# A change to a kernel

A Trainium2 kernel in raw Bass. Each change is traced through the code before it is run; then its result is given, and at the end why.

## The kernel

This version passes the check below. Parts that the changes do not touch are left out, as marked.

~~~python
from contextlib import ExitStack
import concourse.bass as bass
from concourse import mybir
F32 = mybir.dt.float32
BF16 = mybir.dt.bfloat16
I32 = mybir.dt.int32
ALU = mybir.AluOpType
ACT = mybir.ActivationFunctionType
AX = mybir.AxisListType
P = 128
EPS = 1e-5
NEG_BIG = -1.0e38
CH = 16
ZCOLS = 1024
SUB = 2
STEPS = 8
TILES = STEPS * SUB
TOK1 = 256
# ... lines 19 to 24 stand in the diff
FAR_SRC = 64 * P
class Shapes:
    def __init__(self, x, src, gat_W, w1, w2):
        self.N, self.D = x.shape
        self.E = src.shape[0]
        self.H = gat_W.shape[1]
        self.HD = gat_W.shape[2]
        self.NT = -(-self.N // P)
# ... lines 33 to 38 left out
        self.W = self.H * self.HW + 1
        self.G1 = (2 * self.N + self.NX1 * (TOK1 - 1)) // TOK1
# ... lines 41 to 43 left out
        self.BG = -(-(self.BLOCKS + 1) // P)
        self.PARTS = -(-self.E // P)
        self.PG = -(-self.PARTS // P)
        self.BATCH = -(-(self.BLOCKS + self.NT) // STEPS)
# ... lines 48 to 54 left out
class Core:
    def __init__(self, nc, ctx):
        self.nc, self.ctx = nc, ctx
        self.used = []
    def sem(self, name):
        self.used.append(self.nc.alloc_semaphore(name))
        return self.used[-1]
# ... lines 62 to 65 left out
    def sems(self, name, n):
        return [self.sem(f"{name}_{j}") for j in range(n)]
    def sb(self, ctx, name, shape, dt=F32):
        return ctx.enter_context(self.nc.sbuf_tensor(name, shape, dt))
    def ps(self, ctx, name, shape, dt=F32):
        return ctx.enter_context(self.nc.psum_tensor(name, shape, dt))
    def dram(self, name, shape, dt=F32):
        return self.nc.dram_tensor(name, shape, dt, kind="Internal").ap()
class Chain:
    def __init__(self, eng, sem, start=0):
        self.eng, self.sem, self.n = eng, sem, start
# ... lines 77 to 79 left out
    def link(self, ins):
        self.mark(ins)
        self.eng.wait_ge(self.sem, self.n)
    def join(self):
        self.eng.wait_ge(self.sem, self.n)
class RoundTable:
    def __init__(self, nc, engine, row, depth, lag, top):
        self.nc, self.engine, self.row, self.depth, self.lag, self.top = nc, engine, row, depth, lag, top
# ... lines 88 to 97 left out
def staged(eng, steps, stages, depth, tables=()):
    def tick(i, j):
        for s, stage in stages:
            back, slot = (0, j - s) if j >= s else (1, j - s + depth)
            if not isinstance(i, int):
                stage(i - back, slot, i * depth + (j - s), False)
            elif 0 <= i * depth + j - s < steps:
                stage(i - back, slot, i * depth + j - s, i == back)
    def fetch(i):
        for table in tables:
            table.fetch(i)
    rounds = steps // depth
    for i in range(2):
        fetch(i)
        for j in range(depth):
            tick(i, j)
    with eng.Fori(2, rounds) as i:
        fetch(i)
        for j in range(depth):
            tick(i, j)
    if any(lag for lag, _ in stages):
        fetch(rounds)
    for j in range(max(lag for lag, _ in stages)):
        tick(rounds, j)
def rows_of(dram, S):
    full = dram[0:(S.NT - 1) * P, :].rearrange("(i p) d -> p i d", p=P)
    tail = dram[(S.NT - 1) * P:S.N, :]
    return full, tail
def setup(k, S, ins, C, pj):
    nc = k.nc
    ld = k.sem("weights_loaded")
    io = k.sem("iota_written")
# ... lines 130 to 203 left out
def project_nodes(k, S, C, tag, x_res, rhs, n_out, out_sb, xn_all=None, affine=None, zeroed=(), xn_rows=None, final=None):
# ... lines 205 to 217 left out
    with ExitStack() as ctx:
        zf = k.sb(ctx, f"{tag}_slot_zeros", [P, ZCOLS]) if zeroed else None
        st = k.sb(ctx, f"{tag}_stats", [P, GROUP, 6])
# ... lines 221 to 227 left out
        po = k.ps(ctx, f"{tag}_po", [P, 2, 512])
# ... lines 229 to 353 left out
class Projection:
    FIRST = 4
    def __init__(self, k, S, C, T, ctx, x, x_dram):
        self.nc, self.S, self.C, self.T, self.x, self.x_dram = k.nc, S, C, T, x, x_dram
# ... lines 358 to 369 left out
        self.st = k.sb(ctx, "x_stats", [P, S.NT, 6])
# ... lines 371 to 374 left out
        S = self.S
# ... lines 376 to 378 left out
        self.rest = k.sb(ctx, "terms_rest", [P, GROUP, S.H])
        self.pt = k.ps(ctx, "x_T_ps", [P, 2, 512])
        self.po = k.ps(ctx, "gat_products_ps", [P, 2, 512])
    def pad(self, pool):
        pool.memset(self.x[:, self.S.NT - 1, :], 0.0).then_inc(self.xl, 1)
    def load(self, act):
        S = self.S
        act.wait_ge(self.xl, 1)
        full, tail = rows_of(self.x_dram, S)
        for g in range(S.NT // GROUP):
            hi = min((g + 1) * GROUP, S.NT - 1)
            act.dma_start(self.x[:, g * GROUP:hi, :], full[:, g * GROUP:hi, :]).then_inc(self.xl, 16)
        act.dma_start(self.x[0:S.TAIL, S.NT - 1, :], tail).then_inc(self.xl, 16)
    def half(self, n):
        cut = self.FIRST * GROUP
        return (0, cut) if n == 0 else (cut, self.S.NT)
    def statistics(self, dve, n):
        lo, hi = self.half(n)
# ... lines 397 to 401 left out
        dve.nop(nofuse=True)
        for t in range(lo, hi):
            dve.bn_aggr(self.mv[:, t, :], self.st[:, t, :]).then_inc(self.ls, 1)
    def root(self, act, n):
        lo, hi = self.half(n)
        act.wait_ge(self.ls, 2 * hi)
        self.nc.scalar.activation(self.sd[:, lo:hi], self.mv[:, lo:hi, 1], ACT.Sqrt, bias=self.C.eps[:, 0:1]).then_inc(self.rt, 1)
    def scales(self, dve, n):
        lo, hi = self.half(n)
        dve.wait_ge(self.rt, n + 1)
        dve.reciprocal(self.rs[:, lo:hi], self.sd[:, lo:hi]).then_inc(self.rc, 1)
# ... lines 413 to 438 left out
    def copy(self, act, g):
# ... lines 440 to 445 left out
        for t in range(first, first + GROUP):
# ... lines 447 to 449 left out
            self.nc.scalar.copy(self.pr[:, t, :], self.po[:, t % 2, 0:self.n_out]).then_inc(self.ev, 1)
    def terms(self, dve, g):
        S = self.S
# ... lines 453 to 459 left out
        dve.memset(self.pr[:, at, S.W - 1:S.W], 1.0).then_inc(self.tm, 1)
# ... lines 461 to 463 left out
    def store(self, sp, g):
        S = self.S
        a, b = g * GROUP, (g + 1) * GROUP
        sp.wait_ge(self.tm, g + 1)
        sp.dma_start(self.T.h[a * P:b * P, :].rearrange("(i p) d -> p i d", p=P), self.pr[:, a:b, 0:S.W]).then_inc(self.hs, 16)
    def stored(self, sp):
        sp.wait_ge(self.hs, 16 * (self.S.NT // GROUP))
def edge_lists(k, S, ins, T, pj):
    nc = k.nc
    BG = S.BG
    full = S.E // (BLK * P)
    rest = S.BLOCKS - 1 - full * P
    tail = S.E - (S.BLOCKS - 1) * BLK
    assert full == BG - 1 and 0 < rest < P - 1 and 0 < tail < BLK
    pd = k.sem("edge_pads_written")
    ld = k.sem("edge_lists_loaded")
    ch = k.sem("edge_lists_chain")
    st = k.sem("edge_lists_stored")
    with ExitStack() as ctx:
# ... lines 483 to 485 left out
        low = k.sb(ctx, "src_low", [P, BG, BLK])
        val = k.sb(ctx, "edge_code", [P, BG, BLK])
        sf = k.sb(ctx, "src_float", [P, BG, BLK])
        df = k.sb(ctx, "dst_float", [P, BG, BLK])
        fs = k.sb(ctx, "starts_flag", [P, BG, BLK])
# ... lines 491 to 496 stand in the diff
        own = slice(1, 1 + BLK)
        def cells(first, pitch, parts, groups):
            return bass.AP(tensor=dst.tensor, offset=first, ap=[[pitch, parts], [P * BLK, groups], [1, 1]])
        @block.gpsimd
        def _(pool):
# ... lines 502 to 507 stand in the diff
            (si[0:rest, full, :], src[at:at + rest * BLK].rearrange("(p e) -> p e", e=BLK)),
            (di[0:rest, full, own], dst[at:at + rest * BLK].rearrange("(p e) -> p e", e=BLK)),
            (si[rest:rest + 1, full, 0:tail], src[S.E - tail:S.E].rearrange("(p e) -> p e", p=1)),
            (di[rest:rest + 1, full, 1:1 + tail], dst[S.E - tail:S.E].rearrange("(p e) -> p e", p=1)),
            (di[1:P, 0:full, 0:1], cells(BLK - 1, BLK, P - 1, full)),
# ... lines 513 to 518 left out
        def _(sp):
            sp.wait_ge(pd, 3)
            for out, data in loads:
                sp.dma_start(out, data, allow_slow_non_contiguous=True).then_inc(ld, 16)
            def rows(dram, a):
# ... lines 524 to 539 stand in the diff
            def flat(t):
                return t[:, :, :].rearrange("p g e -> p (g e)")
            dve.wait_ge(pd, 3)
            dve.wait_ge(ld, 16 * len(loads))
# ... lines 544 to 561 left out
        def _(act):
            pj.root(act, 0)
# ... lines 564 to 576 stand in the diff
        self.cr = k.sem("codes_local")
# ... lines 578 to 599 stand in the diff
        def put(n, s, row, sem):
            sp.wait_ge(self.tc, n + 1)
            sp.nop(nofuse=True)
            sp.dma_start(self.T.codes[bass.ds(s, 1), :, :].rearrange("a p c -> p (a c)"), row).then_inc(sem, 16)
# ... lines 604 to 608 left out
    def stored(self, sp):
        for m in range(2):
            sp.wait_ge(self.cs[m], 16 * (self.S.G1 // 2))
        sp.wait_ge(self.xs, 16 * self.rest)
    def gather(self, pool, t):
        def take(s, out, sem):
            pool.indirect_dma_start(
                out=out.rearrange("p a e -> p (a e)"), out_offset=None, in_=self.T.gnn[:, :],
                in_offset=bass.IndirectOffsetOnAxis(ap=self.C.vpart[:, s:s + 1], axis=0)).then_inc(sem, 16)
        if t >= 2:
            pool.wait_ge(self.tp, self.order(t - 2) + 1)
# ... lines 620 to 644 stand in the diff
            for x in self.rest_at(t):
                s = self.S.G1 + x
                dve.wait_ge(self.xg, 16 * self.rest)
# ... lines 648 to 660 stand in the diff
            if not isinstance(n, int) or n >= 1:
                pe.wait_ge(self.tc, n)
            for a in range(2):
# ... lines 664 to 672 stand in the diff
        return stage
    def copy(self, act):
        def stage(i, b, t, first):
            act.wait_ge(self.tp, self.order(t) + 1)
            if not isinstance(t, int) or t >= 2:
                act.wait_ge(self.cs[b], i * 16)
            self.nc.scalar.copy(self.row[:, b, :], self.pt[:, 0:2 * P]).then_inc(self.tc, 1)
            for x in self.rest_at(t):
# ... lines 681 to 694 stand in the diff
    PB, PG, W = S.PARTS, S.PG, S.NT
    ld = k.sem("block_ends_loaded")
    ul = k.sem("part_ends_loaded")
    pd = k.sem("part_pads_written")
    zr = k.sem("zeros_written")
    ch = k.sem("tables_chain")
    io = k.sem("tables_iota")
# ... lines 702 to 714 left out
    sg = k.sems("step_rows_gathered", SG)
# ... lines 716 to 720 left out
    with ExitStack() as ctx:
# ... lines 722 to 736 left out
        sb = k.sb(ctx, "step_block", [P, SG])
# ... lines 738 to 746 left out
        pc = k.sb(ctx, "part_units_summed", [P, PG])
# ... lines 748 to 762 left out
        half = -(-NB // 2)
# ... lines 764 to 766 left out
        def ends_of(first, n, out):
            rows, rest = n // PG, n % PG
            lo = -(-max(-first, 0) // P)
# ... lines 770 to 837 left out
        def _(dve):
# ... lines 839 to 915 left out
            dve.nop(nofuse=True).then_inc(bi, 1)
# ... lines 917 to 929 left out
        def _(pe):
            pj.multiply(pe, 0)
            pe.wait_ge(ut, 1)
            pe.matmul(pg[:, A_OFF:A_OFF + 1], C.upper[:, :], pc[:, PG - 1:PG], start=True, stop=True).then_inc(uo, 1)
            pe.wait_ge(rr, 1)
            for n in range(4):
# ... lines 936 to 938 left out
                pe.matmul(pw[:, n % 2, 0:hi - lo], C.ones[0:1, :], row[:, a, lo:hi], start=True, stop=True).then_inc(bp, 1)
# ... lines 940 to 949 left out
            steps = us_r[:, :, :].rearrange("p s c -> p (s c)")
# ... lines 951 to 953 left out
            pe.matmul(pg[:, A_COL:A_COL + 2 * NQ], C.ones[:, :], steps, start=True, stop=True).then_inc(uc, 1)
# ... lines 955 to 971 left out
def gat_edges(k, S, C, T, acc):
    nc = k.nc
    H, HD, HW, W, NT = S.H, S.HD, S.HW, S.W, S.NT
    NB = S.BATCH
    RING = 4
    FEATS = W - 1
    TH = TILES * H
    PIECES = 3
# ... lines 980 to 985 stand in the diff
    li = k.sems("gat_sources_loaded", RING)
    lg = k.sems("gat_flags_loaded", RING)
    lt = k.sems("gat_targets_loaded", 2)
    ga = k.sems("gat_rows_gathered", RING)
# ... lines 990 to 1004 left out
    ex = k.sem("gat_numerators_ready")
    ms = k.sem("gat_messages_ready")
    rp = k.sem("gat_rescale_ready")
    rs = k.sem("gat_window_rescaled")
# ... lines 1009 to 1014 stand in the diff
        fl = k.sb(ctx, "gat_flags", [TH, RING, 2, P])
        lst = k.sb(ctx, "gat_least", [H, RING, 2, TILES])
        loc = k.sb(ctx, "gat_targets", [P, 2, TILES * P], BF16)
        g = k.sb(ctx, "gat_rows", [P, RING, TILES, W])
        oT = k.sb(ctx, "gat_onehot_T", [P, TILES, P], BF16)
# ... lines 1020 to 1031 left out
        car = k.sb(ctx, "gat_carries", [TH, 2])
        junk = k.sb(ctx, "gat_junk", [TH, 2, TILES])
        u = k.sb(ctx, "gat_src_terms", [P, TH])
        v = k.sb(ctx, "gat_dst_terms", [P, TILES, H])
# ... lines 1036 to 1041 stand in the diff
        pV = k.ps(ctx, "gat_dst_terms_ps", [P, TILES, PIECES, H])
        pH = k.ps(ctx, "gat_small_ps", [P, 512])
        po = k.ps(ctx, "gat_sum_ps", [P, BANKS, 512])
        block = ctx.enter_context(nc.Block())
        A_TOT, A_CAR, A_PREV, A_RES = 0, 2 * TILES, 4 * TILES, 4 * TILES + H
        def until(eng, sem, value):
            if not isinstance(value, int) or value > 0:
                eng.wait_ge(sem, value)
# ... lines 1050 to 1063 left out
        def _(sp):
            sp.dma_start(tab[:, :], T.window.rearrange("(b k) -> b k", b=1)).then_inc(wt, 16)
            def turn(n):
                sp.wait_ge(ot, n + 1)
                sp.nop(nofuse=True)
                until(sp, oc, n)
                sp.nop(nofuse=True)
                sp.dma_start_transpose(ob[:, :, :], oT[:, :, :].rearrange("p t e -> p (t e)")).then_inc(tr, 16)
            def slot(n, i, a):
                b = a % RING
# ... lines 1074 to 1079 stand in the diff
                sp.dma_start(idx[:, b, :], C.sources[:, :, :, :].rearrange("p j k t -> p (j k t)")[:, bass.ds(n * TILES, TILES)]).then_inc(li[b], 16)
                if a >= RING:
                    sp.wait_ge(mx, n - (RING - 1))
                    sp.nop(nofuse=True)
# ... lines 1084 to 1086 left out
                sp.dma_start(lst[:, b, :, :], T.least[:, bass.ds(n * TILES, TILES)].partition_broadcast(H)).then_inc(lg[b], 16)
# ... lines 1088 to 1094 left out
        def _(pool):
            pool.iota(sel_i[:, :], pattern=[[H, TILES]], base=0, channel_multiplier=-1).then_inc(io, 1)
            def slot(n, i, a):
# ... lines 1098 to 1100 left out
                if a >= RING:
                    pool.wait_ge(sc, n * STEPS - STEPS * (RING - 1))
                    pool.nop(nofuse=True)
                for t in range(TILES):
                    pool.indirect_dma_start(
                        out=g[:, b, t, :], out_offset=None, in_=T.h[:, :],
                        in_offset=bass.IndirectOffsetOnAxis(ap=idx[:, b, t:t + 1], axis=0)).then_inc(ga[b], 16)
            rounds(pool, slot, 0)
        @block.scalar
        def _(act):
            act.wait_ge(cn, 7)
            def src_terms(k, i, a):
                b = a % RING
                act.wait_ge(ga[b], i * (16 * TILES) + 16 * TILES)
                nc.scalar.copy(u[:, :].rearrange("p (t h) -> p t h", h=H),
                               g[:, b, :, 0:FEATS].rearrange("p t (h c) -> p t h c", c=HW)[:, :, :, HD]).then_inc(us, 1)
            def numerators(k, a):
# ... lines 1118 to 1122 left out
                nc.scalar.activation(f[:, a % 2, :], q[0:1, TH:TH + H], ACT.Exp).then_inc(ex, 1)
# ... lines 1124 to 1131 left out
            def onehots(n, a):
                b = a % RING
                if a >= RING:
                    act.wait_ge(sc, n * STEPS - STEPS * (RING - 1))
                act.wait_ge(tr, n * 16 + 16)
                nc.scalar.copy(o[:, b, :, :], ob[:, :, :]).then_inc(oc, 1)
# ... lines 1138 to 1147 left out
        def _(dve):
            dve.wait_ge(io, 1)
            dve.tensor_copy(run[:, 0, 0:TILES], sel_i[:, :]).then_inc(cn, 1)
            dve.memset(cb[:, :, :, :], NEG_BIG).then_inc(cn, 1)
            dve.memset(z[:, :], 0.0).then_inc(cn, 1)
# ... lines 1153 to 1158 stand in the diff
            dve.tensor_scalar(run[:, 1, 0:TILES], run[:, 0, 0:TILES], -float(H), None, ALU.is_gt).then_inc(cn, 1)
            dve.wait_ge(cn, 9)
            dve.tensor_tensor(tsel[:, :], tsel[:, :], run[:, 1, 0:TILES], ALU.mult).then_inc(cn, 1)
            dve.wait_ge(cn, 10)
            dve.tensor_reduce(esel[:, :], C.ident[:, :].rearrange("p (t h) -> p h t", h=H), AX.X, ALU.add).then_inc(cn, 1)
            dve.wait_ge(wt, 16)
# ... lines 1165 to 1170 stand in the diff
                dve.wait_ge(xt, k + 1)
                dve.tensor_tensor_scan(run[:, 0, :], fl[:, b, 0, :], pX, NEG_BIG, ALU.add, ALU.max).then_inc(ch, 1)
# ... lines 1173 to 1201 left out
            def exponents(k, a):
# ... lines 1203 to 1206 left out
                dve.tensor_tensor(z[:, 0:TH], u[:, :], v[:, :, :].rearrange("p t h -> p (t h)"), ALU.add).then_inc(ch, 1)
                dve.tensor_tensor(z[:, TH:2 * TH], pM, v[:, :, :].rearrange("p t h -> p (t h)"), ALU.add).then_inc(ch, 1)
                dve.tensor_tensor(z[0:1, 2 * TH:], pH[0:1, A_PREV:A_PREV + H], v[0:1, 0, :], ALU.add).then_inc(ch, 1)
# ... lines 1210 to 1215 left out
                dve.tensor_tensor(q[0:1, TH:], z[0:1, 2 * TH:], z[0:1, TH:TH + H], ALU.subtract).then_inc(eq, 1)
# ... lines 1217 to 1232 left out
            def add(j, s, w):
                dve.wait_ge(sc, j * STEPS + (s + 1))
                if s:
# ... lines 1236 to 1241 stand in the diff
                h = STEPS // 2
                if now and tail:
                    w = windows(mybir.EngineType.DVE, (n - 3) * STEPS + h, STEPS)
                elif now:
# ... lines 1246 to 1251 stand in the diff
                    for s in (h, h + 1):
                        add(n - 3, s, w[s - h])
                if now:
# ... lines 1255 to 1272 left out
                    exponents(n - 1, a - 1)
                if now:
                    for s in (2, 3):
                        add(n - 2, s, w[h + s])
            rounds(dve, slot, 3)
        @block.tensor
        def _(pe):
            pe.wait_ge(cn, 11)
            pe.transpose(pXM[0:H, 0, :], esel[:, :], C.ident[:, :]).then_inc(cn, 1)
            pe.wait_ge(cn, 13)
# ... lines 1283 to 1310 left out
            def scatter(j, a, s):
# ... lines 1312 to 1315 left out
                    pe.wait_ge(oc, j + 1)
                until(pe, ad, j * STEPS + (s + 1 - BANKS))
# ... lines 1318 to 1323 stand in the diff
                until(pe, vr, n)
                for t in range(TILES):
                    last = pe.matmul(pV[:, t, :, :].rearrange("p s h -> p (s h)"), oT[:, t, :],
                                     C.adst[:, bass.ds(w[t // SUB], 1), :].rearrange("p a h -> p (a h)"),
                                     start=True, stop=True)
                last.then_inc(pv, 1)
            def slot(n, i, a):
                chain, now, tail = 1 <= a <= NB, 2 <= a <= NB + 1, 3 <= a <= NB + 2
                h = STEPS // 2
                if a < NB:
                    w = windows(mybir.EngineType.PE, n * STEPS, STEPS)
                if now:
                    factors(n - 2, a - 2)
                if chain:
                    turn_terms(n - 1)
                if tail:
                    for s in (h + 2, h + 3):
                        scatter(n - 3, a - 3, s)
                if chain:
                    move_totals(n - 1)
                if now:
# ... lines 1345 to 1358 left out
class AttentionRows:
    def __init__(self, k, S, C, T, ctx, acc, x_res, xn, x_dram):
        self.nc, self.S, self.C, self.acc, self.x_res, self.xn, self.x_dram = k.nc, S, C, acc, x_res, xn, x_dram
        self.y1 = T.y1
        self.groups = S.NT // GROUP
        self.feats = S.W - 1
        self.pm = k.sem("residual_pad_clear")
        self.xl = k.sems("residual_x_loaded", self.groups)
# ... lines 1367 to 1375 left out
    def load(self, sp):
        full, tail = rows_of(self.x_dram, self.S)
        sp.wait_ge(self.pm, 1)
        for g in range(self.groups):
            a, b = g * GROUP, min((g + 1) * GROUP, self.S.NT - 1)
            sp.dma_start(self.xn[:, a:b, :], full[:, a:b, :]).then_inc(self.xl[g], 16)
        sp.dma_start(self.xn[0:self.S.TAIL, self.S.NT - 1, :], tail).then_inc(self.xl[self.groups - 1], 16)
        sp.wait_ge(self.zm, 1)
        self.filled = zero_fill(sp, [self.y1[0:2 * self.S.ROWS, :], *self.more], self.zf, self.zs)
    def loaded(self, sp):
        sp.wait_ge(self.zs, self.filled)
    def turn(self, pe, g):
        pass
    def add(self, pool):
        S = self.S
        pool.memset(self.xn[:, S.NT - 1, :], 0.0).then_inc(self.pm, 1)
        pool.memset(self.zf[:, :], 0.0).then_inc(self.zm, 1)
        for g in range(self.groups):
            pool.wait_ge(self.ym, g + 1)
            y = self.y[:, g % 2, :, :]
            pool.tensor_tensor(y, y, self.C.gat_bias[:, :].unsqueeze(1).to_broadcast([P, GROUP, S.D]), ALU.add).then_inc(self.yb, 1)
    def divide(self, dve, g):
        S = self.S
# ... lines 1399 to 1408 left out
        dve.tensor_tensor(self.y[:, g % 2, :, :].rearrange("p n (h d) -> p n h d", h=S.H), heads[:, at, :, 0:S.HD],
                          self.den[:, at, :].unsqueeze(3).to_broadcast([P, GROUP, S.H, S.HD]), ALU.mult).then_inc(self.ym, 1)
    def make(self, dve, g):
# ... lines 1412 to 1417 left out
        dve.wait_ge(self.xl[g], 32 if g == self.groups - 1 else 16)
# ... lines 1419 to 1421 left out
def rows_and_logits(k, S, C, tag, front, x_res, rhs, n_out, logits, xn, xn_rows, affine):
    nc = k.nc
    NG = S.NT // GROUP
# ... lines 1425 to 1433 left out
    with ExitStack() as ctx:
        st = k.sb(ctx, f"{tag}_stats", [P, S.NT, 6])
# ... lines 1436 to 1440 left out
        po = k.ps(ctx, f"{tag}_po", [P, 2, 512])
# ... lines 1442 to 1480 left out
        def _(act):
# ... lines 1482 to 1488 left out
            def turned(t):
                act.wait_ge(tp, t + 1)
                data = pt[:, t % 2, 0:2 * P].rearrange("p (c n) -> p c n", c=2)
# ... lines 1492 to 1542 left out
def combine_and_split(k, S, C, T, weight, rows, x_res, z, zb3):
    nc = k.nc
    NG, W = S.NT // GROUP, S.D
# ... lines 1546 to 1559 left out
    pc = k.sem("pieces_copied")
# ... lines 1561 to 1563 left out
    with ExitStack() as ctx:
        deg = k.sb(ctx, "degree_root", [P, 2, S.NT])
        y = k.sb(ctx, "mid_taken", [P, 2, 2, GROUP, W])
        st = k.sb(ctx, "mid_stats", [P, GROUP, 6])
# ... lines 1568 to 1575 left out
        po = k.ps(ctx, "mid_products_ps", [P, 2, 512])
# ... lines 1577 to 1582 left out
        def _(sp):
            def load(g):
                if g >= 2:
                    sp.wait_ge(xa, 2 * (g - 1))
                for n in range(2):
                    own = rows[n * S.ROWS:(n + 1) * S.ROWS, :].rearrange("(i p) d -> p i d", p=P)
                    sp.dma_start(y[:, g % 2, n, :, :], own[:, at(g), :]).then_inc(gt[g], 16)
# ... lines 1590 to 1608 left out
        def _(act):
# ... lines 1610 to 1622 left out
            def products(g):
                turned(g * GROUP)
                for t in tiles(g):
# ... lines 1626 to 1628 left out
                    for a in range(2):
                        half = slice(a * P, (a + 1) * P)
                        last = nc.scalar.activation(z[:, t, half], po[:, t % 2, half], ACT.Copy, scale=C.dinv[:, a, t:t + 1])
                    last.then_inc(ev, 1)
            def piece(g, n):
                if n:
                    act.wait_ge(rr, 2 * g + n)
                    data = r[:, :, :]
                else:
# ... lines 1638 to 1640 left out
                    data = z[:, at(g), :]
# ... lines 1642 to 1661 left out
        def _(dve):
# ... lines 1663 to 1686 left out
            def residual(g):
                steps = 2 * GROUP + 1
                dve.wait_ge(ev, (g + 1) * GROUP)
                for t in tiles(g):
                    for a in range(2):
                        half = slice(a * P, (a + 1) * P)
# ... lines 1693 to 1697 left out
            def rest(g, n):
# ... lines 1699 to 1702 left out
                data = z[:, at(g), :] if n == 1 else r[:, :, :]
# ... lines 1704 to 1739 left out
def gnn_dense(k, S, C, T, z, x_res, zb3, acc):
    nc = k.nc
    NT, NQ, NC = S.NT, S.SUPER, CHUNKS
    SLOTS = 4
# ... lines 1744 to 1747 left out
    HITS = 2
    PAIRS = CHUNK * DUO // HITS
    PARTS = 2 * NT // GROUP
# ... lines 1751 to 1759 left out
    io = k.sem("dense_iota")
    cl = k.sems("codes_loaded", SLOTS)
# ... lines 1762 to 1772 left out
    with ExitStack() as ctx:
# ... lines 1774 to 1786 left out
        py = k.ps(ctx, "back_ps", [P, 2, 512])
# ... lines 1788 to 1790 left out
        def until(eng, sem, value):
            if not isinstance(value, int) or value > 0:
                eng.wait_ge(sem, value)
# ... lines 1794 to 1806 left out
        def _(sp):
            def load(q):
                if q >= SLOTS:
                    sp.wait_ge(oh, NC // DUO * (q - SLOTS + 1))
                sp.dma_start(ct[:, q % SLOTS, :, :].rearrange("p a u -> p (a u)"), T.codes[q, :, :])\
                  .then_inc(cl[q % SLOTS], 16)
            def turn(q):
                sp.wait_ge(ae, NC * (q + 1))
                if q:
                    sp.wait_ge(te, 16 * q)
                if q >= SLOTS:
                    sp.wait_ge(yf, PARTS * ((q - SLOTS) // 2 + 1))
                sp.dma_start_transpose(AV[:, q % SLOTS, :].rearrange("p (h n) -> p h n", h=NT),
                                       AT[:, q % 2, :, :].rearrange("p h v -> p (h v)")).then_inc(te, 16)
# ... lines 1821 to 1837 left out
        def _(dve):
# ... lines 1839 to 1844 left out
            def onehots(q, r, k, c):
                n = c // DUO % SLOTS
                if c == 0:
                    dve.wait_ge(cl[k % SLOTS], r * 16 + 16)
                until(dve, bu, q * NC + (c + DUO - DUO * SLOTS))
                at = slice(CHUNK * c, CHUNK * (c + DUO))
                for out, w, a in ((ol, P, 1), (oj, NT, 0)):
                    shape = [P, PAIRS, w, HITS]
                    last = dve.tensor_tensor(out[:, n, :, :, :],
                                             ct[:, k % SLOTS, a, at].rearrange("p (u t) -> p u t", t=HITS).unsqueeze(2)
                                             .to_broadcast(shape),
                                             io_b[:, 0:w, :].unsqueeze(1).to_broadcast(shape), ALU.is_equal)
                last.then_inc(oh, 1)
# ... lines 1858 to 1877 left out
            def sums(q, k, c):
                if c == MERGE and 2 <= k <= NQ + 1:
                    add_back(q, k)
                if 3 <= k <= NQ + 2:
                    for g in front_done[c]:
                        add_front(q, k, g)
                if c == NC - 1 and 1 <= k <= NQ:
                    sum_back(q, k)
# ... lines 1886 to 1961 left out
def gnn_finish(k, S, C, T, z, acc, x_res):
    nc = k.nc
    NT = S.NT
# ... lines 1965 to 1971 left out
    with ExitStack() as ctx:
# ... lines 1973 to 1991 left out
        def _(dve):
            for n, (a, b) in enumerate(parts):
                shape = [P, b - a, P]
# ... lines 1995 to 2014 left out
class Final:
    OPS = 6
    def __init__(self, k, S, T, ctx, out, tiles):
        self.S, self.T, self.out = S, T, out
# ... lines 2019 to 2023 left out
    def keep(self, sp, x_res):
        S = self.S
        sp.dma_start(self.T.x.rearrange("(i p) d -> p i d", p=P), x_res).then_inc(self.xs, 16)
        full, tail = rows_of(self.out, S)
        sp.dma_start(full, x_res[:, 0:S.NT - 1, :]).then_inc(self.os, 16)
        sp.dma_start(tail, x_res[0:S.TAIL, S.NT - 1, :]).then_inc(self.os, 16)
# ... lines 2030 to 2033 left out
        NT = self.S.NT
# ... lines 2035 to 2038 left out
    def tiles(self, k, ctx, Q):
        D = self.S.D
# ... lines 2041 to 2047 left out
        self.cl = k.sb(ctx, "out_clamped", [P, D])
# ... lines 2049 to 2073 left out
    def outs(self, dve, i, b, t, product, bias, rows, made, ready):
# ... lines 2075 to 2097 left out
def route(k, S, C, tag, tok, logits, bias, choices, n_exp, capacity, src_of, dst_of, weight, gtab, final=None):
    nc = k.nc
    NT, X = S.NT, n_exp
    groups = S.G1 if capacity is None else S.G2
# ... lines 2102 to 2106 left out
    io = k.sem(f"{tag}_route_iota")
# ... lines 2108 to 2110 left out
    RING = 4
    with ExitStack() as ctx:
# ... lines 2113 to 2116 left out
        both = k.sb(ctx, f"{tag}_both", [P, NT, X])
# ... lines 2118 to 2134 left out
        hi = k.sb(ctx, f"{tag}_slot_tile", [P, choices, NT])
        lo = k.sb(ctx, f"{tag}_slot_lane", [P, choices, NT])
# ... lines 2137 to 2279 left out
def experts(k, S, C, tag, tok, groups, F, func, xn, y, src_of, dst_of, w1, b1, w2, b2, expert_of, tables, affine=None, final=None):
# ... lines 2281 to 2283 left out
    D = S.D
# ... lines 2285 to 2293 left out
    with ExitStack() as ctx:
# ... lines 2295 to 2304 left out
        py = k.ps(ctx, f"{tag}_out_ps", [P, 2, 512])
        side = DenseTables(k, S, C, tables, ctx) if tables is not None else None
# ... lines 2307 to 2311 left out
        def _(sp):
            def load(i, b, t, first):
                e = expert_of(sp, t)
                if not first:
                    sp.wait_ge(yc, (t - 1) * Q)
                    sp.nop(nofuse=True)
                sp.dma_start(w1s[:, b, :, :], w1[bass.ds(e, 1), :, :].rearrange("a (c p) f -> p (a c) f", p=P)).then_inc(wl[b], 16)
                sp.dma_start(b1s[:, b, :], b1[bass.ds(e, 1), :].rearrange("a (p c) -> p (a c)", p=P)).then_inc(wl[b], 16)
                sp.dma_start(w2s[:, b, :, :], w2[bass.ds(e, 1), :, :].rearrange("a (p c) d -> p (a c) d", p=P)).then_inc(wl[b], 16)
                sp.dma_start(b2s[:, b, :], b2[bass.ds(e, 1), :].rearrange("a d -> (a d)").partition_broadcast(P)).then_inc(wl[b], 16)
# ... lines 2322 to 2327 left out
        def _(pool):
            def take(t):
                if t >= 2:
                    pool.wait_ge(tp, 2 * (t - 1))
                for q in range(Q):
                    pool.indirect_dma_start(
                        out=xr[:, t % 2, q, :], out_offset=None, in_=xn[:, :],
                        in_offset=bass.IndirectOffsetOnAxis(ap=src_of[:, t * Q + q:t * Q + q + 1], axis=0)).then_inc(xl[t % 2], 16)
# ... lines 2336 to 2352 left out
            for b in range(2):
                pool.wait_ge(ys[b], 16 * Q * (groups // 2))
        @block.tensor
        def _(pe):
            def turn(i, b, t, first):
                pe.wait_ge(xl[b], i * (16 * Q) + 16 * Q)
                if not (first and b == 0):
                    pe.wait_ge(tc, t * 2)
                for c in range(2):
                    for q in range(Q):
                        last = pe.transpose(px[:, c, q * P:(q + 1) * P], xr[:, b, q, c * P:(c + 1) * P], C.ident[:, :])
                    last.then_inc(tp, 1)
            def hidden(i, b, t, first):
# ... lines 2366 to 2374 left out
            def outs(i, b, t, first):
# ... lines 2376 to 2381 left out
                                         start=f == 0, stop=f == FC - 1)
                    last.then_inc(yp, 1)
# ... lines 2384 to 2391 stand in the diff
                for f in range(FC):
                    act.wait_ge(hp, t * FC + (f + 1))
                    if f == 0 and not (first and b == 0):
                        act.wait_ge(yp, t * Q)
                    nc.scalar.activation(hT[:, f, :], ph[:, f % 2, 0:tok], func, bias=b1s[:, b, f:f + 1]).then_inc(hc, 1)
# ... lines 2397 to 2403 stand in the diff
            def turned(i, b, t, first):
                for c in range(2):
# ... lines 2406 to 2413 left out
            def outs(i, b, t, first):
# ... lines 2415 to 2422 left out
            if final is not None:
                dve.memset(final.lim[:, :], 0.0)
# ... lines 2425 to 2434 stand in the diff
    S = Shapes(ins["x"], ins["src"], ins["L0_gnn_W"], ins["L0_ffn_W1"], ins["L1_ffn_w1"])
    NT, D, H = S.NT, S.D, S.H
    with ExitStack() as top:
        k = Core(nc, top)
        C, T = Namespace(), Namespace()
        C.ident = k.sb(top, "ident", [P, P])
        C.ones = k.sb(top, "ones", [P, P])
        C.iota = k.sb(top, "iota", [P, P])
        C.upper = k.sb(top, "upper", [P, P])
        C.lower = k.sb(top, "lower", [P, P])
        C.wiota = k.sb(top, "wiota", [P, NT])
        C.eps = k.sb(top, "eps", [P, 1])
        C.one = k.sb(top, "one", [P, 1])
        C.waug = k.sb(top, "w_aug", [P, 2, D + 2 * H])
        C.wfb = k.sb(top, "w_fb", [P, 2, D])
        C.wr = k.sb(top, "w_router", [P, 2, S.NX1])
        C.wg = k.sb(top, "w_gate", [P, 2, S.NX2])
        C.br = k.sb(top, "b_router", [P, S.NX1])
        C.bg = k.sb(top, "b_gate", [P, S.NX2])
        C.gat_bias = k.sb(top, "gat_bias", [P, D])
        C.gnn_bias = k.sb(top, "gnn_bias", [P, D])
        C.gamma = k.sb(top, "gamma", [P, 2])
        C.beta = k.sb(top, "beta", [P, 2])
        C.eps2 = k.sb(top, "eps_squared", [P, 1])
        C.in_deg = k.sb(top, "in_deg", [P, NT])
        C.out_deg = k.sb(top, "out_deg", [P, NT])
        C.dinv = k.sb(top, "inv_root_degrees", [P, 2, NT])
        C.vnode = k.sb(top, "vrow_nodes", [P, S.SUPER], I32)
        C.vlocal = k.sb(top, "vrow_local", [P, S.SUPER])
        C.vpart = k.sb(top, "vrow_part", [P, S.SUPER], I32)
        C.vcode = k.sb(top, "vrow_node_code", [P, S.SUPER])
        C.swin = k.sb(top, "super_window", [1, S.SUPER], I32)
        T.h = k.dram("h_rows", [NT * P, S.W])
        T.x = k.dram("residual_rows", [NT * P, D])
        T.zf3 = k.dram("zf_piece_rows", [NT * P, 3 * P], BF16)
        T.gnn = k.dram("gnn_part_rows", [S.BG * P * SUB, 2 * P])
        T.gat = k.dram("gat_block_rows", [S.BG * P, 4 * BLK])
        T.local = k.dram("gat_step_targets", [S.SG * P, BLK], BF16)
# ... lines 2473 to 2480 stand in the diff
        T.y1 = k.dram("moe1_rows_out", [2 * S.ROWS + S.G1 * TOK1, D])
        T.weight = k.dram("token_weights", [S.ROWS, 1])
        wide = k.sb(top, "x_res_wide", [P, NT * S.W])
        acc = wide[:, :].rearrange("p (n c) -> p n c", c=S.W)
# ... lines 2485 to 2496 left out
        def moe(weight, tag, tok, rhs, bias, choices, X, capacity, affine, groups, F, func, y, w, tables, zeroed, out=None):
# ... lines 2498 to 2539 left out
def kernel(**inputs):
# ... lines 2541 to 2549 left out
    shape = inputs["x"].shape
# ... lines 2551 to 2554 left out
~~~

## The check

Each version is built for the chip and then run in the instruction-level simulator with its race detector on. The run must end, and the outputs must be finite and agree with the reference within bounds. A version can fail by a data race, a semaphore race, a deadlock, NaN or inf, wrong values, a read of memory that it has not written, or a refusal by the build. The simulator fills memory that was never written with NaN and refuses most reads of bytes that still belong to an earlier tile.

## Change 1, to the kernel above

~~~diff
--- before.py
+++ after.py
@@ -19,6 +19,7 @@
 TOK2 = 512
 GROUP = 7
 BLK = 256
+SPREAD = 8
 CHUNK = 8
 CHUNKS = P // CHUNK
 FAR_DST = -1000000
@@ -491,6 +492,10 @@
         fe = k.sb(ctx, "ends_flag", [P, BG, BLK])
         hi = k.sb(ctx, "src_hi", [P, BG * BLK], BF16)
         lo = k.sb(ctx, "src_lo", [P, BG * BLK], BF16)
+        bulk, wrap = full * BLK, BLK // SPREAD
+        assert bulk % CH == 0 and wrap % CH == 0 and (rest + 1) * SPREAD < P and bulk + wrap < S.BATCH * CH
+        void = k.sb(ctx, "src_void", [P, 2, S.BATCH * CH - bulk], BF16)
+        vd = k.sem("src_void_written")
         block = ctx.enter_context(nc.Block())
         src, dst = ins["src"], ins["dst"]
         at = full * P * BLK
@@ -502,6 +507,7 @@
             pool.memset(si[:, full, :], FAR_SRC).then_inc(pd, 1)
             pool.memset(di[:, full, :], FAR_DST).then_inc(pd, 1)
             pool.memset(di[0:1, 0, 0:1], -1).then_inc(pd, 1)
+            pool.memset(void[:, :, :], float(P)).then_inc(vd, 1)
         loads = [
             (si[:, 0:full, :], src[0:at].rearrange("(g p e) -> p g e", p=P, e=BLK)),
             (di[:, 0:full, own], dst[0:at].rearrange("(g p e) -> p g e", p=P, e=BLK)),
@@ -524,16 +530,24 @@
                 return dram.rearrange("(g p) c -> p g c", p=P)[:, :, a * BLK:(a + 1) * BLK]
             def halves(a):
                 return T.gnn.rearrange("(g p t) (a e) -> p g t a e", p=P, t=SUB, a=2)[:, :, :, a, :]
+            def wrapped(a):
+                return T.halves[0:(rest + 1) * SPREAD, a, bulk:bulk + wrap].rearrange("(r q) e -> r q e", q=SPREAD)
             def split(t):
                 return t[:, :, :].rearrange("p g (t e) -> p g t e", t=SUB)
             stores = [(4, rows(T.gat, 0), sf[:, :, :]), (5, rows(T.gat, 1), df[:, :, :]),
-                      (7, T.hi[:, :], hi[:, :]), (7, T.lo[:, :], lo[:, :]),
+                      *[(7, T.halves[:, a, 0:bulk], data[:, 0:bulk]) for a, data in enumerate((hi, lo))],
+                      *[(7, wrapped(a), data[0:rest + 1, bulk:bulk + BLK].rearrange("r (q e) -> r q e", q=SPREAD))
+                        for a, data in enumerate((hi, lo))],
                       (10, rows(T.gat, 2), fs[:, :, :]), (10, rows(T.gat, 3), fe[:, :, :]),
                       *[(10, halves(a)[:, :, t, :], split(data)[:, :, t, :]) for a, data in enumerate((val, low)) for t in range(SUB)]]
+            sp.wait_ge(vd, 1)
+            lane = (rest + 1) * SPREAD
+            sp.dma_start(T.halves[lane:P, :, bulk:bulk + wrap], void[lane:P, :, 0:wrap]).then_inc(st, 16)
+            sp.dma_start(T.halves[:, :, bulk + wrap:S.BATCH * CH], void[:, :, wrap:]).then_inc(st, 16)
             for n, out, data in stores:
                 sp.wait_ge(ch, n)
                 sp.dma_start(out, data).then_inc(st, 16)
-            sp.wait_ge(st, 16 * len(stores))
+            sp.wait_ge(st, 16 * (len(stores) + 2))
         @block.vector
         def _(dve):
             c = Chain(dve, ch)
@@ -564,13 +578,8 @@
 class DenseTables:
     def __init__(self, k, S, C, T, ctx):
         self.nc, self.S, self.C, self.T = k.nc, S, C, T
-        self.steps = S.BG * BLK // CH
         self.rest = S.SUPER - S.G1
-        assert self.steps == 2 * S.G1 and S.G1 % 2 == 0 and self.rest > 0
-        self.ld = k.sem("count_lists_loaded")
-        self.tb = k.sem("count_table_ready")
-        self.co = k.sem("count_onehots_ready")
-        self.cu = k.sem("count_onehots_used")
+        assert S.G1 % 2 == 0 and self.rest > 0
         self.rg = k.sems("part_rows_gathered", 2)
         self.xg = k.sem("rest_rows_gathered")
         self.xs = k.sem("rest_codes_stored")
@@ -578,22 +587,13 @@
         self.tp = k.sem("codes_turned")
         self.tc = k.sem("codes_copied")
         self.cs = k.sems("codes_stored", 2)
-        self.hi = k.sb(ctx, "count_hi", [P, S.BG * BLK], BF16)
-        self.lo = k.sb(ctx, "count_lo", [P, S.BG * BLK], BF16)
-        self.io = k.sb(ctx, "count_iota", [P, P, 2], BF16)
-        self.ohl = k.sb(ctx, "count_onehot_lo", [P, 2, CH // 2, P, 2], BF16)
-        self.ohh = k.sb(ctx, "count_onehot_hi", [P, 2, CH // 2, S.NT, 2], BF16)
         self.vr = k.sb(ctx, "part_rows", [P, 2, 2, P])
         self.vx = k.sb(ctx, "rest_rows", [P, self.rest, 2, P])
         self.row = k.sb(ctx, "codes_out", [P, 2, 2 * P], BF16)
         self.rx = k.sb(ctx, "rest_codes_out", [P, self.rest, 2 * P], BF16)
-        self.pd = k.ps(ctx, "source_counts_ps", [P, 512])
         self.pt = k.ps(ctx, "codes_ps", [P, 512])
     def order(self, t):
         return t if isinstance(t, int) and t < 2 else t + self.rest
-    def load(self, act):
-        act.dma_start(self.hi[:, :], self.T.hi[:, :]).then_inc(self.ld, 16)
-        act.dma_start(self.lo[:, :], self.T.lo[:, :]).then_inc(self.ld, 16)
     def rest_at(self, t):
         return range(self.rest) if isinstance(t, int) and t == 1 else ()
     def store(self, sp):
@@ -620,25 +620,8 @@
         take(t, self.vr[:, t % 2, :, :], self.rg[t % 2])
         for x in self.rest_at(t):
             take(self.S.G1 + x, self.vx[:, x, :, :], self.xg)
-    def table(self, dve):
-        dve.tensor_copy(self.io[:, :, :], self.C.iota[:, :].unsqueeze(2).to_broadcast([P, P, 2])).then_inc(self.tb, 1)
-        dve.wait_ge(self.tb, 1)
-    def onehots(self, dve, n, j):
-        if not isinstance(n, int) or n >= 2:
-            dve.wait_ge(self.cu, n - 1)
-        elif n == 0:
-            dve.wait_ge(self.ld, 32)
-        for out, data, w in ((self.ohl, self.lo, P), (self.ohh, self.hi, self.S.NT)):
-            shape = [P, CH // 2, w, 2]
-            last = dve.tensor_tensor(out[:, j, :, :, :],
-                                     data[:, bass.ds(n * CH, CH)].rearrange("p (u t) -> p u t", t=2).unsqueeze(2).to_broadcast(shape),
-                                     self.io[:, 0:w, :].unsqueeze(1).to_broadcast(shape), ALU.is_equal)
-        last.then_inc(self.co, 1)
     def compare(self, dve):
         def stage(i, b, t, first):
-            if not isinstance(t, int) or t >= 1:
-                for j in range(2):
-                    self.onehots(dve, t * 2 + (j - 2), j)
             dve.wait_ge(self.rg[b], i * 16 + 16)
             dve.tensor_scalar(self.vr[:, b, 0, :], self.vr[:, b, 0, :], self.C.vcode[:, bass.ds(t, 1)], None,
                               ALU.subtract).then_inc(self.cr, 1)
@@ -648,13 +631,6 @@
                 dve.tensor_scalar(self.vx[:, x, 0, :], self.vx[:, x, 0, :], self.C.vcode[:, s:s + 1], None,
                                   ALU.subtract).then_inc(self.cr, 1)
         return stage
-    def sums(self, pe, n, j):
-        pe.wait_ge(self.co, n + 1)
-        for c in range(CH):
-            last = pe.matmul(self.pd[:, 0:self.S.NT], self.ohl[:, j, c // 2, :, c % 2], self.ohh[:, j, c // 2, :, c % 2],
-                             start=isinstance(n, int) and n == 0 and c == 0,
-                             stop=isinstance(n, int) and n == self.steps - 1 and c == CH - 1)
-        last.then_inc(self.cu, 1)
     def turn(self, pe):
         def turned(n, rows):
             pe.wait_ge(self.cr, n + 1)
@@ -664,9 +640,6 @@
                 last = pe.transpose(self.pt[:, a * P:(a + 1) * P], rows[:, a, :], self.C.ident[:, :])
             last.then_inc(self.tp, 1)
         def stage(i, b, t, first):
-            if not isinstance(t, int) or t >= 1:
-                for j in range(2):
-                    self.sums(pe, t * 2 + (j - 2), j)
             turned(self.order(t), self.vr[:, b, :, :])
             for x in self.rest_at(t):
                 turned(2 + x, self.vx[:, x, :, :])
@@ -681,14 +654,6 @@
                 act.wait_ge(self.tp, 3 + x)
                 self.nc.scalar.copy(self.rx[:, x, :], self.pt[:, 0:2 * P]).then_inc(self.tc, 1)
         return stage
-    def last(self, dve, pe):
-        for eng, step in ((dve, self.onehots), (pe, self.sums)):
-            if eng is not None:
-                for j in range(2):
-                    step(eng, self.steps - 2 + j, j)
-    def keep(self, dve):
-        dve.wait_ge(self.cu, self.steps)
-        dve.tensor_scalar(self.C.in_deg[:, :], self.pd[:, 0:self.S.NT], 1.0, None, ALU.add)
 def edge_tables(k, S, C, ins, T, pj):
     nc = k.nc
     NB, NQ, SG = S.BLOCKS, S.SUPER, S.SG
@@ -980,6 +945,7 @@
     BANKS = 4
     PART = TILES // 4
     CHAIN = 9
+    COUNT = 3
     io = k.sem("gat_iota")
     cn = k.sem("gat_constants_ready")
     wt = k.sem("gat_windows_loaded")
@@ -1009,6 +975,9 @@
     sc = k.sem("gat_step_summed")
     ad = k.sem("gat_step_added")
     ch = k.sem("gat_exponent_chain")
+    cl = k.sems("count_halves_loaded", RING)
+    co = k.sem("count_onehots_ready")
+    cd = k.sem("counts_added")
     with ExitStack() as ctx:
         tab = k.sb(ctx, "gat_windows", [1, S.SG * P], I32)
         idx = k.sb(ctx, "gat_sources", [P, RING, TILES], I32)
@@ -1036,6 +1005,10 @@
         z = k.sb(ctx, "gat_sums", [P, 2 * TH + H])
         q = k.sb(ctx, "gat_exponents", [P, TH + H])
         f = k.sb(ctx, "gat_factors", [1, 2, H])
+        hl = k.sb(ctx, "count_halves", [P, RING, 2, CH], BF16)
+        iob = k.sb(ctx, "count_iota", [P, P, 2], BF16)
+        ohl = k.sb(ctx, "count_onehot_lo", [P, CH // 2, P, 2], BF16)
+        ohh = k.sb(ctx, "count_onehot_hi", [P, CH // 2, NT, 2], BF16)
         pXM = k.ps(ctx, "gat_turned_ps", [P, 2, P])
         pX, pM = pXM[:, 0, :], pXM[:, 1, :]
         pW = k.ps(ctx, "gat_numerators_ps", [P, TILES, H])
@@ -1074,6 +1047,10 @@
                 if a >= NB:
                     turn(n - 2)
                     return
+                if a >= RING:
+                    sp.wait_ge(co, n - (RING - 1) + 2)
+                    sp.nop(nofuse=True)
+                sp.dma_start(hl[:, b, :, :], T.halves[:, :, bass.ds(n * CH, CH)]).then_inc(cl[b], 16)
                 if a >= RING:
                     sp.wait_ge(ga[b], i * (16 * TILES))
                     sp.nop(nofuse=True)
@@ -1153,6 +1130,9 @@
             dve.memset(q[:, :], 0.0).then_inc(cn, 1)
             dve.memset(minus[:, :], -1.0).then_inc(cn, 1)
             dve.tensor_scalar(nodes[:, :], C.wiota[:, 0:1], -1.0, None, ALU.mult).then_inc(cn, 1)
+            dve.tensor_copy(iob[:, :, :], C.iota[:, :].unsqueeze(2).to_broadcast([P, P, 2])).then_inc(co, 1)
+            dve.memset(C.in_deg[:, :], 1.0).then_inc(co, 1)
+            dve.wait_ge(co, 2)
             dve.memset(acc[:, :, :], 0.0).then_inc(cn, 1)
             dve.wait_ge(cn, 7)
             dve.tensor_scalar(tsel[:, :], run[:, 0, 0:TILES], 0.0, None, ALU.is_le).then_inc(cn, 1)
@@ -1165,6 +1145,17 @@
             dve.wait_ge(cn, 12)
             dve.tensor_copy(eselT[:, :], pXM[0:H, 0, :]).then_inc(cn, 1)
             dve.wait_ge(cn, 13)
+            def count_onehots(j, i, a):
+                b = a % RING
+                dve.wait_ge(cl[b], i * 16 + 16)
+                if a:
+                    dve.wait_ge(sc, j * STEPS - (STEPS - COUNT - 1))
+                for out, half, w in ((ohl, 1, P), (ohh, 0, NT)):
+                    shape = [P, CH // 2, w, 2]
+                    last = dve.tensor_tensor(out[:, :, :, :],
+                                             hl[:, b, half, :].rearrange("p (u t) -> p u t", t=2).unsqueeze(2).to_broadcast(shape),
+                                             iob[:, 0:w, :].unsqueeze(1).to_broadcast(shape), ALU.is_equal)
+                last.then_inc(co, 1)
             def totals(k, i, a):
                 b = a % RING
                 dve.wait_ge(lg[b], i * 32 + 32)
@@ -1236,6 +1227,9 @@
                     dve.wait_ge(ad, j * STEPS + s)
                 else:
                     dve.wait_ge(rs, j + 1)
+                if s == COUNT:
+                    until(dve, cd, j)
+                    dve.tensor_tensor(C.in_deg[:, :], C.in_deg[:, :], po[:, s % BANKS, W:W + NT], ALU.add).then_inc(cd, 1)
                 dve.tensor_tensor(window(w), window(w), po[:, s % BANKS, 0:W], ALU.add).then_inc(ad, 1)
             def slot(n, i, a):
                 chain, now, tail = 1 <= a <= NB, 2 <= a <= NB + 1, 3 <= a <= NB + 2
@@ -1246,6 +1240,8 @@
                     w = [None] * h + list(windows(mybir.EngineType.DVE, (n - 2) * STEPS, h))
                 elif tail:
                     w = windows(mybir.EngineType.DVE, (n - 3) * STEPS + h, h)
+                if now:
+                    count_onehots(n - 2, i - (1 if a % RING < 2 else 0), a - 2)
                 if chain:
                     totals(n - 1, i - (1 if a % RING == 0 else 0), a - 1)
                 if tail:
@@ -1318,6 +1314,11 @@
                 for t in range(SUB):
                     last = pe.matmul(po[:, s % BANKS, 0:W], o[:, b, s * SUB + t, :], g[:, b, s * SUB + t, :],
                                      start=t == 0, stop=t == SUB - 1)
+                if s == COUNT:
+                    pe.wait_ge(co, j + 3)
+                    for c in range(CH):
+                        last = pe.matmul(po[:, s % BANKS, W:W + NT], ohl[:, c // 2, :, c % 2], ohh[:, c // 2, :, c % 2],
+                                         start=c == 0, stop=c == CH - 1)
                 last.then_inc(sc, 1)
             def dst_terms(n, w):
                 pe.wait_ge(ot, n + 1)
@@ -2384,8 +2385,7 @@
             if side is None:
                 staged(pe, groups, [(1, hidden), (0, turn), (1, outs)], 2)
             else:
-                staged(pe, groups, [(1, hidden), (0, turn), (1, outs), (1, side.turn(pe))], 2)
-                side.last(None, pe)
+                staged(pe, groups, [(1, hidden), (1, side.turn(pe)), (0, turn), (1, outs)], 2)
         @block.scalar
         def _(act):
             def hidden(i, b, t, first):
@@ -2397,7 +2397,6 @@
             if side is None:
                 staged(act, groups, [(0, hidden)], 2)
             else:
-                side.load(act)
                 staged(act, groups, [(1, side.copy(act)), (0, hidden)], 2)
         @block.vector
         def _(dve):
@@ -2425,10 +2424,7 @@
             if side is None:
                 staged(dve, groups, [(0, turned), (1, outs)], 2)
             else:
-                side.table(dve)
                 staged(dve, groups, [(0, turned), (1, outs), (0, side.compare(dve))], 2)
-                side.last(dve, None)
-                side.keep(dve)
 class Namespace:
     pass
 def gnn_moe_kernel(nc, ins, out):
@@ -2473,8 +2469,7 @@
         T.flags = k.dram("gat_tile_flags", [S.SG * P * SUB, 2 * P])
         T.least = k.dram("gat_tile_least", [2, S.SG * P * SUB])
         T.window = k.dram("gat_step_windows", [S.SG * P], I32)
-        T.hi = k.dram("source_his", [P, S.BG * BLK], BF16)
-        T.lo = k.dram("source_los", [P, S.BG * BLK], BF16)
+        T.halves = k.dram("source_halves", [P, 2, S.BATCH * CH], BF16)
         T.steps = k.dram("unit_steps", [(S.SUPER + 1) * P, 2])
         T.codes = k.dram("unit_codes", [S.SUPER, P, 2 * P], BF16)
         T.xn = k.dram("normal_rows", [S.ROWS, D])
~~~

### Trace

1. The hunks, in order.
- New constant `SPREAD = 8`.
- `edge_lists`: `bulk = full*256`, `wrap = 32`, SBUF `void`, semaphore `vd`.
- Pool memsets `void` to 128.0.
- SP stores `hi` and `lo` into `T.halves` (bulk plus a wrapped tail), adds two pad DMAs, and waits for `st` at `16*(len(stores)+2)`.
- `DenseTables` loses `ld, tb, co, cu`, the count buffers, PSUM `pd`, and `load, table, onehots, sums, last, keep`.
- `gat_edges`: `COUNT = 3`, semaphores `cl[4], co, cd`, SBUF `hl, iob, ohl, ohh`.
- SP loads `hl[:, b]` in each slot.
- DVE sets up `iob` and `in_deg = 1`, gains `count_onehots`, and adds the counts in `add` at s = 3.
- PE runs 16 count matmuls into `po[:, 3, W:W+NT]`.
- `experts`: PE stages reordered, side calls removed.
- `T.halves` of shape [128, 2, BATCH*16] replaces `T.hi` and `T.lo`.

2. Is every byte of `T.halves` written once?
- Columns 0:bulk, all 128 rows: the two bulk stores.
- Columns bulk:bulk+32, rows 0:(rest+1)*8: `wrapped(a)`, [rest+1, 8, 32] on both sides. The SBUF side splits 256 free columns into 8×32 and keeps partitions in dim 0.
- The same columns, rows lane:128: the first pad DMA. Columns bulk+32:BATCH*16: the second, from `void[:, :, wrap:]`, width BATCH*16−bulk−32.
- The regions are disjoint and cover the tensor. All are bf16, so no DMA casts.
- `sp.wait_ge(vd, 1)` orders the memset before the pad reads. `stores` grows by two entries, and the final wait counts 16 for every DMA.
- The pad 128.0 matches no iota value 0..127. Dropped partitions rest+1..127 of the last group held only `FAR_SRC` pads.

3. Do the new asserts hold? The sizes are not printed. The removed assert gives BG*256/16 = 2*G1, so G1 = 8*BG. BATCH = ceil((BLOCKS+NT)/8) with BLOCKS = 128*full+rest+1, so BATCH*16 − bulk is 2*(rest+1+NT) rounded up to a multiple of 16. `FIRST * GROUP` = 28 lies below NT, so this is at least 64 > 32. `(rest + 1) * SPREAD < P` needs rest ≤ 14; rest depends on E, which is not given.

4. The ring `hl` on SP. For a ≥ 4 it waits `co >= n - 3 + 2 = n - 1`. `co` is 2 after setup and j+3 after `count_onehots(j)`. The slot's previous user is batch n−4, giving n−1. Trip n = 4: co ≥ 3, batch 0 done. Trip n = 9: co ≥ 8, batch 5, slot 1. One semaphore per slot, and the next DMA on it is gated by the consumer, so `cl[b]` never has two DMAs in flight. The last load reads columns (NB−1)*16:NB*16, in range.

5. DVE's wait on `cl[b]`. `rounds` is left out; `ga[b], i*(16*TILES)` shows i as the round n // 4. Slot a = 2: batch 0, i = 0, waits 16. Slot a = 4: batch 2, a%4 = 0, i−1 = 0, `cl[2] >= 16`. Slot a = 6: batch 4, i = 1, `cl[0] >= 32`. These agree with the loads.

6. The single buffers `ohl`, `ohh`. Writer j waits `sc >= j*8 - 4 = (j-1)*8 + 4`, the increment of step s = 3 of batch j−1, which now sits on the last count matmul. The Trainium skill, "TensorE: Matmul & The Clock Gate", states that matmuls finish in program order, so that increment covers all 16 reads. PE's read waits `co >= j + 3`. The `if a:` guard skips the negative value for batch 0.

7. Can these waits cycle? DVE slot n begins with `count_onehots(n-2)`, needing scatter(n−3, 3). DVE slot n−1 ended with `add(n-3, 3)`, which already waited for `sc >= (n-3)*8 + 4`, so the wait is met on arrival. PE's `co` wait in scatter(n−2, 3) is served at the head of DVE slot n. That needs SP's load of batch n−2, issued two slots earlier, whose own `co` wait is for batch n−6. No cycle follows.

8. PSUM bank 3 now holds two groups. The scatter group has `start=t == 0, stop=t == SUB - 1` and is complete before the count group's `start=c == 0`. The Trainium skill, "PSUM — Partial Sum Buffer", states that a first matmul clears the written-bits of the bank but not its data, and warns only against two groups open at once. Columns 0:W keep their sums. At s = 7 the bank gets a fresh start and overwrites 0:W. W+NT ≤ 512: `w_aug` is D+2H wide with D = 256, so W is near 256+2H, and NT ≤ 64 by `FAR_SRC = 64 * P`, leaving room for small H. Both operands are bf16; `ohl[:, c//2, :, c%2]` has 128 columns.

9. Reads of bank 3 by DVE. `add(j, 3)` waits `sc >= j*8 + 4`, which covers both groups. The new `tensor_tensor` has one PSUM input, fp32. The read-modify-write of `in_deg` across batches is ordered by `until(dve, cd, j)`: j = 0 no wait (`dve.wait_ge(co, 2)` covers the memset), j = 1 waits 1. Does `until` work with a register j? It emits the wait whenever the value is not an int.

10. Reuse of bank 3 by PE. Scatter(j, 7) waits `ad >= j*8 + 4`, the increment of the window add at s = 3. The count read precedes it on DVE but increments `cd`, which PE never awaits. Is the count read then ordered before PE's write? The PSUM page above states that the VectorE queue is strict FIFO; the warning in the Trainium skill, "VectorE: DVE Perf Modes", concerns visibility of writes, whereas this is an earlier read. The count read has ended when the later add completes. The count columns themselves are next written at scatter(j+1, 3), after `ad >= (j+1)*8`, later still.

11. Setup neighbours. The two new DVE ops increment `co`, so the `cn` counts 7, 9, 10, 13 are untouched. `wait_ge(co, 2)` comes before any `count_onehots` increment, so only the setup ops can meet it.

12. Who reads `C.in_deg`? It was final at the end of the first `experts` call and is now final at the end of `gat_edges`, which runs earlier. The `+ 1.0` of `keep` becomes the memset to 1.0. The last add is in batch NB−1; the block's end and the reader's lines are left out.

13. The reordered PE stages in `experts`. Removed waits are on `ld, tb, co, cu` only, all for removed work. Tick t on PE: hidden(t−1), side.turn(t−1), turn(t), outs(t−1). side.turn(t−1) needs `cr` from compare(t−1), last in DVE tick t−1, behind turned(t−1) and outs(t−2), both fed by PE tick t−1. It also needs `tc` from copy(t−2), first in ACT tick t−1, before ACT's hidden(t−1). The gather for t−1 waits on side turn t−3. Every dependency points to an earlier PE position.

14. Space. `gat_edges` grows per partition by 256 + 512 + 4096 + 32*NT bytes, under 7 KiB; the total cannot be formed from the printed lines. No PSUM is added there, and `experts` frees a bank. Semaphores: seven added, four removed.

15. Weighing. No printed line yields a certain fault. The riskiest new access is DVE's read of `po[:, 3, W:W + NT]` against PE's later write to bank 3, closed by `until(pe, ad, j * STEPS + (s + 1 - BANKS))` through DVE's in-order execution; a race report there is the likeliest failure. Next come a refusal for SBUF space, registers or the `rest` assert, none decidable here. The forecast is a pass.

Verdict before the run: it passes the check (chance of passing: 66 in 100).

### Result

The version passed the check. It also gave the right result on a Trainium2 chip.

## Why change 1 passed

A near version failed with a data race:

~~~text
PsumBankConflict: PSUM bank conflict (core 0): DVE READ(gat_numerators_ps) and the earlier PE WRITE(gat_numerators_ps) both use PSUM bank 1, partitions 0-31, and nothing orders them: the earlier instruction is PE instruction #313 and engine DVE is only synchronized with PE instructions through #297.
Prior Instruction I-3807 :  PE Matmult out=[dt.float32@gat_numerators_ps_set+128:[[512, 128], [1, 49]]] in=[dt.bfloat16@count_onehot_hi_set+687:[[784, 128], [2, 49]], dt.bfloat16@count_onehot_lo_set+1793:[[2048, 128], [2, 128]]] start_tensor_calc=False stop_tensor_calc=False tile_size=(128, 128) tile_position=(0, 0)  update:S[count_onehots_used]++1
[cut]
~~~

From that version to this one (the hunks that bear on the fault; 9 others are left out):

~~~diff
--- before.py
+++ after.py
@@ -1011,7 +1012,5 @@
         pXM = k.ps(ctx, "gat_turned_ps", [P, 2, P])
         pX, pM = pXM[:, 0, :], pXM[:, 1, :]
-        pWC = k.ps(ctx, "gat_numerators_ps", [P, 512])
-        pW = pWC[:, 0:TH].rearrange("p (t h) -> p t h", h=H)
-        pc = pWC[:, TH:TH + NT]
+        pW = k.ps(ctx, "gat_numerators_ps", [P, TILES, H])
         pV = k.ps(ctx, "gat_dst_terms_ps", [P, TILES, PIECES, H])
         pH = k.ps(ctx, "gat_small_ps", [P, 512])
@@ -1238,6 +1241,6 @@
                 elif tail:
                     w = windows(mybir.EngineType.DVE, (n - 3) * STEPS + h, h)
-                if a < NB:
-                    count_onehots(n, i, a)
+                if now:
+                    count_onehots(n - 2, i - (1 if a % RING < 2 else 0), a - 2)
                 if chain:
                     totals(n - 1, i - (1 if a % RING == 0 else 0), a - 1)
@@ -1338,6 +1338,4 @@
                 if chain:
                     turn_terms(n - 1)
-                if a < NB:
-                    counts(n, a)
                 if tail:
                     for s in (h + 2, h + 3):
~~~

The riskiest choice is the PSUM home of the count matmuls. In the near version, `pc = pWC[:, TH:TH + NT]` shared one bank with `pW`. The count matmul in the message updates only `count_onehots_used`. The message names a PE write into `gat_numerators_ps` from the one-hot buffers and a DVE read of that tensor, both in bank 1 and unordered; the read is likely of `pW` (lines left out). The Trainium skill, "PSUM — Partial Sum Buffer", gives the rule: two engines on one bank and quadrant collide even on disjoint columns, so the guard goes by bank.

This version writes the counts to `po[:, s % BANKS, W:W + NT]` inside `scatter`, ahead of `last.then_inc(sc, 1)`. With `COUNT = 3`, the wait `dve.wait_ge(sc, j * STEPS + (s + 1))`, value 8j+4, covers the 16 count matmuls before both printed DVE reads of that bank. In the other direction, `until(pe, ad, j * STEPS + (s + 1 - BANKS))` at s = 7 waits for 8j+4, the window add that DVE issues after the count read. The scatter group has stopped before `start=c == 0`, which by the same page clears bits, not data, so columns 0:W keep their sums. The chip run gave the right result.

The trace in hindsight. Steps 9 and 10 decided it, closing both directions on bank 3 with `sc` and `ad`; step 8 closed the written-bits question. The semaphore count in step 14 holds: `gat_edges` gains 4 + 1 + 1 = 6 and `edge_lists` gains `vd`, so seven are added, and `ld, tb, co, cu` are the four removed. The bound "at least 64" in step 3 holds too: with rest ≥ 1 and NT = 49, 2*(rest+1+NT) ≥ 102, rounded up to 112. Steps 3, 5, 8, 12 and 14 rested on unprinted sizes or left-out lines. The pass settles the asserts, the space, the registers and the bank width; the message's 49 columns give NT = 49.

To carry over. When a change puts a new matmul group into spare columns of a PSUM bank already in use, check that each later reader of that bank is ordered after the new group's last matmul, as by an increment that sits on it or on a later matmul, and that PE's next write to the bank is ordered after the last of those reads.
